# A change to a kernel

A Trainium2 kernel in Tile for eight cores. Each change is traced through the code before it is run; then its result is given, and at the end why.

## The inputs

From the reference program:

~~~python
kernel_name = 'mk_macaron_d1_jaxref_r8_874bb7'
~~~

The reference program's inputs, by name, type and shape, before any split over the cores:

~~~text
L0_attn_x: bfloat16 [4, 512, 128]
L0_attn_attn_W: bfloat16 [128, 256]
L0_attn_attn_b: bfloat16 [256]
L0_attn_freq_W: bfloat16 [256, 64]
L0_attn_freq_b: bfloat16 [64]
L0_attn_out_W: bfloat16 [128, 128]
L0_attn_out_b: bfloat16 [128]
L0_attn_proj_W: bfloat16 [128, 128]
L0_attn_proj_b: bfloat16 [128]
L0_attn_identity: bfloat16 [128]
L0_ffn_norm_weight: bfloat16 [128]
L0_ffn_router_w: bfloat16 [8, 128]
L0_ffn_router_b: bfloat16 [8]
L0_ffn_fc1_w: bfloat16 [8, 512, 128]
L0_ffn_fc1_b: bfloat16 [8, 512]
L0_ffn_fc2_w: bfloat16 [8, 128, 512]
L0_ffn_fc2_b: bfloat16 [8, 128]
~~~

## The kernel

This version passes the check below.

~~~python
import contextlib
import math
import concourse.bass as bass
from concourse import mybir
F32 = mybir.dt.float32
BF = mybir.dt.bfloat16
F16 = mybir.dt.float16
I32 = mybir.dt.int32
I16 = mybir.dt.int16
ALU = mybir.AluOpType
ACT = mybir.ActivationFunctionType
AX = mybir.AxisListType
ALL = [list(range(8))]
PASSES = 5
NJ = 16
NT1 = 17.0
TURN = 65536.0
SCALE = TURN / (2.0 * math.pi)
MAGIC = 12582912.0
def input_shard_spec():
    e8 = ("core_a", "core_b", "hbm")
    return {
        "L0_attn_x": (("core_a", "core_b"), None, None),
        "L0_ffn_fc1_w": (e8, None, None),
        "L0_ffn_fc1_b": (e8, None),
        "L0_ffn_fc2_w": (e8, None, None),
        "L0_ffn_fc2_b": (e8, None),
    }
def kernel(tc, ins, outs):
    nc = tc.nc
    x = ins["L0_attn_x"]
    V, S, G_, P = nc.vector, nc.scalar, nc.gpsimd, nc.tensor
    ET = mybir.EngineType
    LNEXP = "natural_log_exp_and_others"
    msched = contextlib.ExitStack()
    msched.enter_context(tc.manual_schedule(engines={ET.DVE, ET.PE, ET.Activation}))
    S.preload_act_table_set(LNEXP)
    with tc.sbuf_pool(name="sb", bufs=1) as sb:
        def T(name, shape, dt=F32):
            return sb.tile(shape, dt, name=name)
        def bcast(dst, src, pattern, stream, kind="repeat"):
            with tc.collective(replica_groups=ALL, shared_outs=[dst], sems=1, stream=stream) as cc:
                (recv,) = cc.sems
                inc = cc.remote_dma_broadcast_einops(dst, src, remote_sem=recv, **{kind: pattern})
                cc.wait_inc(recv, inc, acquire=[dst])
        def col(ap):
            return ap.rearrange("(p o) -> p o", o=1)
        ones = T("ones", [128, 128], BF)
        V.memset(ones[:], 1.0)
        vpid = V.partition_id()
        par = V.snap(vpid % 2)
        xa = T("xa", [128, 4, 128], BF)
        nc.sync.dma_start(out=xa[:], in_=x[0].rearrange("(p r) c -> p r c", r=4))
        wr8 = T("wr8", [8, 128], BF)
        S.dma_start(out=wr8[:], in_=ins["L0_ffn_router_w"][:, :])
        nw8 = T("nw8", [8, 128], BF)
        nc.sync.dma_start(out=nw8[:], in_=ins["L0_ffn_norm_weight"][:].partition_broadcast(8))
        nw = T("nw", [128, 1], BF)
        nc.sync.dma_start(out=nw[:], in_=col(ins["L0_ffn_norm_weight"][:]))
        f1w = T("f1w", [128, 4, 128], BF)
        S.dma_start(out=f1w[:], in_=ins["L0_ffn_fc1_w"][0].rearrange("(p k) h -> p k h", k=4))
        rb = T("rb", [128, 8], BF)
        nc.sync.dma_start(out=rb[:], in_=ins["L0_ffn_router_b"][:].partition_broadcast(128))
        f2w = T("f2w", [128, 512], BF)
        S.dma_start(out=f2w[:], in_=ins["L0_ffn_fc2_w"][0])
        aw = T("aw", [128, 256], BF)
        nc.sync.dma_start(out=aw[:], in_=ins["L0_attn_attn_W"][:, :])
        ow = T("ow", [128, 128], BF)
        nc.sync.dma_start(out=ow[:], in_=ins["L0_attn_out_W"][:, :])
        wf = T("wf", [128, 2, 64], BF)
        nc.sync.dma_start(out=wf[:], in_=ins["L0_attn_freq_W"][:, :].rearrange("(t c) f -> c t f", t=2))
        f1b = T("f1b", [128, 4], BF)
        nc.sync.dma_start(out=f1b[:], in_=ins["L0_ffn_fc1_b"][0].rearrange("(p k) -> p k", k=4))
        bq = T("bq", [128, 1], BF)
        nc.sync.dma_start(out=bq[:], in_=col(ins["L0_attn_attn_b"][0:128]))
        obc = T("obc", [128, 1], BF)
        nc.sync.dma_start(out=obc[:], in_=col(ins["L0_attn_out_b"][:]))
        idc = T("idc", [128, 1], BF)
        nc.sync.dma_start(out=idc[:], in_=col(ins["L0_attn_identity"][:]))
        fbr = T("fbr", [128, 64], BF)
        nc.sync.dma_start(out=fbr[:], in_=ins["L0_attn_freq_b"][:].partition_broadcast(128))
        f2b = T("f2b", [128, 128], BF)
        nc.sync.dma_start(out=f2b[:], in_=ins["L0_ffn_fc2_b"][0].partition_broadcast(128))
        bv = T("bv", [128, 128], BF)
        nc.sync.dma_start(out=bv[:], in_=ins["L0_attn_attn_b"][128:256].partition_broadcast(128))
        obr = T("obr", [128, 128], BF)
        nc.sync.dma_start(out=obr[:], in_=ins["L0_attn_out_b"][:].partition_broadcast(128))
        pw = T("pw", [128, 128], BF)
        nc.sync.dma_start(out=pw[:], in_=ins["L0_attn_proj_W"][:, :])
        pbr = T("pbr", [128, 128], BF)
        nc.sync.dma_start(out=pbr[:], in_=ins["L0_attn_proj_b"][:].partition_broadcast(128))
        idb = T("idb", [128, 128], BF)
        G_.memset(idb[:], 0.0)
        G_.affine_select(out=idb[:], in_=idb[:], compare_op=ALU.not_equal, fill=1.0,
                         base=0, pattern=[[-1, 128]], channel_multiplier=1)
        id8 = T("id8", [8, 8])
        cen = T("cen", [128, 128], BF)
        nwf = T("nwf", [128, 1])
        f1bf = T("f1bf", [128, 4])
        eps10 = T("eps10", [128, 1])
        eps5 = T("eps5", [128, 1])
        on1 = ones[:]
        row1 = ones[0:1, :]
        wn8 = T("wn8", [8, 128])
        wsum = T("wsum", [8, 2])
        wc8 = T("wc8", [8, 128])
        class Banks:
            def __init__(self, name):
                self.pool = tc.psum_pool(name=name, bufs=1, reuse_waits="tile")
                self.ps = self.pool.__enter__()
            def r(self):
                return self.ps.tile([128, 512], F32, name="r", bufs=2)
            def tr(self, n=128):
                return self.r()[:, 0:n // 2].bitcast(BF)
            def one(self, name):
                return self.ps.tile([128, 512], F32, name=name)
            def close(self):
                self.pool.__exit__(None, None, None)
        B = Banks("psm")
        wrT = T("wrT", [128, 8])
        x0b = T("x0b", [128, 2, 128], BF)
        def stats(tag, xin, mul, eps):
            st = T("st" + tag, [128, 2, 6])
            mv = T("mv" + tag, [128, 2, 2])
            bs = T("bs" + tag, [128, 2])
            rs = T("rs" + tag, [128, 2])
            for t in range(2):
                V.bn_stats(out=st[:, t, :], in_=xin[t])
            for t in range(2):
                V.bn_aggr(out=mv[:, t, :], in_=st[:, t, :])
            S.activation(out=bs[:], in_=mv[:, :, 1], func=ACT.Ln, scale=mul, bias=eps[:, 0:1])
            S.activation(out=rs[:], in_=bs[:], func=ACT.Exp, scale=-0.5)
            return mv, rs
        def front(tag, xin, mv, rs, xt, lbank, tbank, early):
            pk = T("pk" + tag, [128, 16])
            src = lbank[:, 0:16].rearrange("p (t e) -> p t e", t=2)
            xn = T("xn" + tag, [128, 2, 128], BF)
            xall = [T("xall%d" % t + tag, [128, 8, 128], BF) for t in range(2)]
            xTb = [T("xTb%d" % t + tag, [128, 128], BF) for t in range(2)]
            pxn = [None, None]
            def norm(t):
                V.tensor_scalar(out=xn[:, t, :], in0=xin[t], scalar1=mv[:, t, 0:1],
                                scalar2=rs[:, t:t + 1], op0=ALU.subtract, op1=ALU.mult)
            def turn(t):
                pxn[t] = tbank(t)
                return P.transpose(pxn[t], xn[:, t, :], idb[:])
            def send(t):
                V.tensor_copy(xTb[t][:], pxn[t])
                bcast(xall[t][:], xTb[t][:], "R p f -> S p R f", "x%d" % t)
            def logits():
                for t in range(2):
                    l = P.matmul(src[:, t, :], lhsT=xt[t], rhs=wrT[:], start=True, stop=True)
                return l
            lg = T("lg" + tag, [128, 2, 8])
            nmx = T("nmx" + tag, [128, 2])
            ex = T("ex" + tag, [128, 2, 8])
            sm = T("sm" + tag, [128, 2])
            rsm = T("rsm" + tag, [128, 2])
            p = T("p" + tag, [128, 8, 2])
            if early:
                norm(0)
                turn(0)
                norm(1)
                turn(1)
                S.activation(out=e18[:], in_=q18[:], func=ACT.Exp)
                V.tensor_copy(wrT[:], pr)
                V.tensor_copy(nwf[:], nw[:])
                send(0)
                send(1)
                f1trans()
                lastp = logits()
                f2p = f2trans()
                V.tensor_scalar(out=cen[:], in0=idb[:], scalar1=-1.0 / 128, scalar2=None, op0=ALU.add)
            else:
                logits()
            for t in range(2):
                V.scalar_tensor_tensor(out=lg[:, t, :], in0=src[:, t, :], scalar=rs[:, t:t + 1], in1=rb[:],
                                       op0=ALU.mult, op1=ALU.add)
            V.tensor_reduce(out=nmx[:], in_=lg[:], axis=AX.X, op=ALU.max, negate=True)
            if early:
                V.tensor_copy(f2T[:].rearrange("p k f -> p (k f)"), f2p)
            else:
                norm(0)
                norm(1)
                turn(0)
                lastp = turn(1)
            for t in range(2):
                laste = S.activation(out=ex[:, t, :], in_=lg[:, t, :], func=ACT.Exp, bias=nmx[:, t:t + 1])
            V.tensor_reduce(out=sm[:], in_=ex[:], axis=AX.X, op=ALU.add)
            if not early:
                send(0)
            V.reciprocal(out=rsm[:], in_=sm[:])
            lastv = V.tensor_tensor(out=p[:].rearrange("p e t -> p t e"), in0=ex[:],
                                    in1=rsm[:].unsqueeze(2).to_broadcast([128, 2, 8]), op=ALU.mult)
            bcast(pk[:].rearrange("p (r t) -> p r t", t=2), p[:], "R p S t -> S p R t", "z", "rearrange")
            if not early:
                send(1)
            return p, pk, xall, ex, (lastv, laste, lastp)
        x0s = [x0b[:, t, :] for t in range(2)]
        xtA = T("xtA", [128, 256])
        f1T = T("f1T", [128, 4, 128], BF)
        f2T = T("f2T", [128, 4, 128], BF)
        w3 = T("w3", [128, 384], BF)
        wqm = T("wqm", [128, 256], BF)
        wqf, wmf, wvc = wqm[:, 0:128], wqm[:, 128:256], w3[:, 256:384]
        bqf = T("bqf", [128, 128])
        bru = T("bru", [128, 128], BF)
        idr = T("idr", [128, 128], BF)
        win = T("win", [128, 256], BF)
        wf2 = wf[:].rearrange("c t f -> c (t f)")
        i18 = T("i18", [128, 18])
        jp1 = i18[:, 1:17]
        q18 = T("q18", [128, 18])
        r18 = T("r18", [128, 18])
        e18 = T("e18", [128, 18])
        d17 = T("d17", [128, 17])
        dw = T("dw", [128, 16])
        def search(tag, pk, fill):
            bank = B.one("pc")
            pc = bank[:, 0:64]
            thr, lo, w, base = e18[:, 1:17], None, None, None
            for it in range(PASSES):
                def tl(name, n=1):
                    return T("%s%d" % (name, it) + tag, [128, n])
                mk = T("mk%d" % (it % 2) + tag, [128, 16, NJ], BF)
                V.tensor_tensor(out=mk[:], in0=pk[:].unsqueeze(2).to_broadcast([128, 16, NJ]),
                                in1=thr.unsqueeze(1).to_broadcast([128, 16, NJ]), op=ALU.is_ge)
                warm((18, 8, 4, 4, 4)[it], bank[:, 128:256])
                for g in range(4):
                    P.matmul(pc, lhsT=on1, rhs=mk[:, 4 * g:4 * g + 4, :], start=(g == 0), stop=(g == 3))
                if 0 < it < PASSES - 1:
                    wq, base = tl("wq"), tl("base", NJ)
                    V.tensor_scalar(out=wq[:], in0=w[:], scalar1=1.0 / NT1, scalar2=None, op0=ALU.mult)
                    V.scalar_tensor_tensor(out=base[:], in0=jp1, scalar=wq[:, 0:1], in1=lo[:].to_broadcast([128, NJ]),
                                           op0=ALU.mult, op1=ALU.add)
                fill(it)
                cn = tl("cn", NJ)
                V.tensor_reduce(out=cn[:], in_=pc.rearrange("p (i j) -> p j i", i=4), axis=AX.X, op=ALU.add)
                jk, nlo = tl("jk", NJ), tl("lo")
                if it == 0:
                    jk2, nw = tl("jk2", NJ), tl("w")
                    V.scalar_tensor_tensor(out=jk[:], in0=cn[:], scalar=256.0, in1=dw[:],
                                           op0=ALU.is_ge, op1=ALU.mult, accum_out=nw[:])
                    V.scalar_tensor_tensor(out=jk2[:], in0=cn[:], scalar=256.0, in1=d17[:, 0:16],
                                           op0=ALU.is_ge, op1=ALU.mult, accum_out=nlo[:])
                    nthr = tl("thr", NJ)
                    V.scalar_tensor_tensor(out=nthr[:], in0=jp1, scalar=nw[:, 0:1], in1=nlo[:].to_broadcast([128, NJ]),
                                           op0=ALU.mult, op1=ALU.add)
                    w = nw
                else:
                    n = tl("n")
                    V.tensor_scalar(out=jk[:], in0=cn[:], scalar1=256.0, scalar2=None, op0=ALU.is_ge,
                                    op1=ALU.add, accum_out=n[:])
                    if it < PASSES - 1:
                        nthr = tl("thr", NJ)
                        V.scalar_tensor_tensor(out=nthr[:], in0=w[:].to_broadcast([128, NJ]), scalar=n[:, 0:1],
                                               in1=base[:], op0=ALU.mult, op1=ALU.add)
                    V.scalar_tensor_tensor(out=nlo[:], in0=n[:], scalar=w[:, 0:1], in1=lo[:],
                                           op0=ALU.mult, op1=ALU.add)
                    if it < PASSES - 1:
                        w = wq
                lo, thr = nlo, nthr[:]
                yield
            gk = T("gk" + tag, [128, 16], BF)
            V.scalar_tensor_tensor(out=gk[:], in0=pk[:], scalar=lo[:, 0:1], in1=pk[:], op0=ALU.is_ge, op1=ALU.mult)
            gr = T("gr" + tag, [128, 8, 2], BF)
            bcast(gr[:], gk[:].rearrange("p (r t) -> p r t", t=2), "R p S t -> S p R t", "g", "rearrange")
            gkf = T("gkf" + tag, [128, 16])
            V.tensor_copy(gkf[:], gk[:])
            yield gkf, gr
        def ffn(tag, xall, pk, fill):
            hTs = [T("hT%d" % t + tag, [128, 4, 1024], BF) for t in range(2)]
            pys = {}
            def fc1(n):
                t, k = n // 4, n % 4
                ph = B.ps.tile([128, 1024], F32, name="ph", bufs=2)
                for hf in range(2):
                    P.matmul(ph[:, hf * 512:(hf + 1) * 512], lhsT=f1T[:, k, :],
                             rhs=xall[t][:, hf * 4:(hf + 1) * 4, :], start=True, stop=True)
                return S.activation(out=hTs[t][:, k, :], in_=ph[:], func=ACT.Gelu, bias=f1bf[:, k:k + 1])
            def fc2(t, ks):
                gs = (1, 0)
                if ks[0] == 0:
                    if t == 1:
                        ph = B.ps.tile([128, 1024], F32, name="ph", bufs=2)
                    for g in gs:
                        b = B.r()[:] if t == 0 else ph[:, g * 512:(g + 1) * 512]
                        pys[t, g] = b.rearrange("p (r f) -> p r f", r=4)
                        P.matmul(pys[t, g], lhsT=row1, rhs=f2b[0:1].unsqueeze(1).to_broadcast([1, 4, 128]),
                                 start=True, stop=False)
                for k in ks:
                    for g in gs:
                        for i in range(4):
                            r = 4 * g + i
                            P.matmul(pys[t, g][:, i, :], lhsT=hTs[t][:, k, r * 128:(r + 1) * 128], rhs=f2T[:, k, :],
                                     start=False, stop=(k == 3 and i == 3))
            yes = [T("ye%d" % t + tag, [128, 8, 128], BF) for t in range(2)]
            yr = [T("yr%d" % t + tag, [128, 8, 128], BF) for t in range(2)]
            def gated(t, g, eng):
                gv = gkf[:].rearrange("p (r t) -> p r t", t=2)[:, 4 * g:4 * g + 4, t]
                if eng is V:
                    V.tensor_tensor(out=yes[t][:, 4 * g:4 * g + 4, :], in0=pys[t, g],
                                    in1=gv.unsqueeze(2).to_broadcast([128, 4, 128]), op=ALU.mult)
                else:
                    for i in range(4):
                        S.activation(out=yes[t][:, 4 * g + i, :], in_=pys[t, g][:, i, :], func=ACT.Copy,
                                     scale=gv[:, i:i + 1])
            def send(t):
                bcast(yr[t][:], yes[t][:], "R p S f -> S p R f", "y%d" % t, "rearrange")
            sr = search(tag, pk, fill)
            fc1(0)
            fc1(1)
            next(sr)
            fc1(2)
            next(sr)
            fc1(3)
            fc2(0, (0,))
            fc1(4)
            next(sr)
            fc2(0, (1,))
            fc1(5)
            fc2(0, (2,))
            next(sr)
            fc1(6)
            fc2(0, (3,))
            last = fc1(7)
            next(sr)
            fc2(1, (0, 1, 2))
            gkf, gr = next(sr)
            fc2(1, (3,))
            gated(0, 1, V)
            gated(0, 0, V)
            send(0)
            gsum = T("gsum" + tag, [128, 2])
            g2 = T("g2" + tag, [128, 2])
            rg = T("rg" + tag, [128, 2])
            V.tensor_reduce(out=gsum[:], in_=gr[:].rearrange("p e t -> p t e"), axis=AX.X, op=ALU.add)
            V.tensor_scalar(out=g2[:], in0=gsum[:], scalar1=1e-9, scalar2=2.0, op0=ALU.max, op1=ALU.mult)
            V.reciprocal(out=rg[:], in_=g2[:])
            gated(1, 1, S)
            gated(1, 0, V)
            send(1)
            fill(PASSES)
            warm(24, B.one("pw"))
            return yr, rg
        def combine(t, yr, po):
            for e in range(8):
                P.matmul(po, lhsT=idb[:], rhs=yr[t][:, e, :], start=(e == 0), stop=(e == 7))
        def residual(out, po, rg, t, xin):
            V.scalar_tensor_tensor(out=out, in0=po, scalar=rg[:, t:t + 1], in1=xin, op0=ALU.mult, op1=ALU.add)
        def warm(n, bank):
            for _ in range(n):
                P.matmul(bank[:, 0:128], lhsT=on1, rhs=on1, start=True, stop=True)
        wb = B.ps.tile([128, 1024], F32, name="ph", bufs=2)
        warm(21, wb)
        V.memset(eps10[:], 1e-10)
        V.memset(eps5[:], 1e-5)
        G_.iota(i18[:], pattern=[[1, 18]], base=0, channel_multiplier=0, allow_small_or_imprecise_dtypes=True)
        G_.tensor_scalar(out=q18[:], in0=i18[:], scalar1=-1.0, scalar2=16.0, op0=ALU.mult, op1=ALU.add)
        G_.tensor_scalar(out=r18[:], in0=q18[:], scalar1=10.0, scalar2=0.0, op0=ALU.subtract, op1=ALU.max)
        G_.tensor_tensor(out=r18[:], in0=r18[:], in1=r18[:], op=ALU.mult)
        G_.tensor_scalar(out=r18[:], in0=r18[:], scalar1=-3.1, scalar2=None, op0=ALU.mult)
        G_.tensor_scalar(out=q18[:], in0=q18[:], scalar1=-0.5, scalar2=None, op0=ALU.mult)
        G_.tensor_tensor(out=q18[:], in0=q18[:], in1=r18[:], op=ALU.add)
        V.tensor_copy(x0b[:], xa[:].rearrange("p (k r) c -> p k r c", r=2)[:, :, bass.ds(par, 1), :]
                      .rearrange("p k o c -> p k (o c)"))
        pxt = B.tr(256)
        for t in range(2):
            P.transpose(pxt[:, t * 128:(t + 1) * 128], x0s[t], idb[:])
        warm(13, wb)
        S.copy(xtA[:], pxt)
        V.tensor_copy(id8[:], idb[0:8, 0:8])
        mvA, rsA = stats("fA", x0s, 1.0 + 1e-5, eps10)
        V.scalar_tensor_tensor(out=wn8[:], in0=wr8[:], scalar=1.0, in1=nw8[:], op0=ALU.mult, op1=ALU.mult,
                               accum_out=wsum[:, 0:1])
        V.tensor_scalar(out=wsum[:, 1:2], in0=wsum[:, 0:1], scalar1=1.0 / 128, scalar2=None, op0=ALU.mult)
        V.tensor_scalar(out=wc8[:], in0=wn8[:], scalar1=wsum[:, 1:2], scalar2=None, op0=ALU.subtract)
        pr = B.one("pc")[:, 0:8]
        P.transpose(pr, wc8[:], id8[:])
        def f1trans():
            pt = B.one("pc")[:, 0:256].bitcast(BF)
            for k in range(4):
                P.transpose(pt[:, k * 128:(k + 1) * 128], f1w[:, k, :], idb[:])
            S.activation(out=f1T[:].rearrange("p k f -> p (k f)"), in_=pt, func=ACT.Copy, scale=nwf[:, 0:1])
        def f2trans():
            pt = B.tr(512)
            for k in range(4):
                P.transpose(pt[:, k * 128:(k + 1) * 128], f2w[:].rearrange("p (f k) -> p f k", k=4)[:, :, k], idb[:])
            return pt
        pA, pkA, xallA, exA, _ = front("A", x0s, mvA, rsA, [xtA[:, 0:128], xtA[:, 128:256]], B.one("pw"),
                                       lambda t: B.tr(), True)
        pair = vpid // 2
        src01 = [V.snap(9 - 9 * par + 2 * pair), V.snap(7 * par + 2 * pair + 1)]
        gdum = T("gdum", [128, 1])
        S.activation(out=gdum[:], in_=exA[:, 1, 0:1], func=ACT.Gelu)
        V.tensor_tensor(out=d17[:], in0=e18[:, 1:18], in1=e18[:, 0:17], op=ALU.subtract)
        V.tensor_copy(f1bf[:], f1b[:])
        V.tensor_tensor(out=dw[:], in0=d17[:, 1:17], in1=d17[:, 0:16], op=ALU.subtract)
        p3 = B.r()
        P.matmul(p3[:, 0:128], lhsT=aw[:, 0:128], rhs=cen[:], start=True, stop=True)
        P.matmul(p3[:, 128:256], lhsT=ow[:], rhs=idb[:], start=True, stop=True)
        P.matmul(p3[:, 256:384], lhsT=cen[:], rhs=aw[:, 128:256], start=True, stop=True)
        V.tensor_scalar(out=dw[:], in0=dw[:], scalar1=1.001 / NT1, scalar2=None, op0=ALU.mult)
        warm(10, wb)
        tot = T("tot", [128, 128])
        hib = T("hib", [128, 128], BF)
        e4 = T("e4", [128, 2])
        shm = T("shm", [128, 128], BF)
        xid = T("xid", [128, 130], BF)
        win0 = T("win0", [128, 128], BF)
        pbs = []
        def fill(it):
            pb = pbs[0] if pbs else None
            if it == 0:
                pb = B.one("pw")
                pbs.append(pb)
                P.matmul(pb[:, 0:128], lhsT=bq[:].to_broadcast([128, 128]), rhs=wf2, start=True, stop=True)
                P.matmul(pb[:, 128:256], lhsT=obc[:].to_broadcast([128, 128]), rhs=wf2, start=True, stop=True)
                P.matmul(pb[:, 256:320], lhsT=idc[:].to_broadcast([128, 128]), rhs=wf[:, 0, :], start=True, stop=True)
                V.tensor_copy(w3[:], p3[:, 0:384])
            elif it == 1:
                V.memset(idr[:], 0.0)
                V.tensor_scalar(out=bqf[:], in0=pb[:, 0:128], scalar1=SCALE, scalar2=None, op0=ALU.mult)
                V.tensor_scalar(out=tot[:, 0:64], in0=fbr[:], scalar1=SCALE, scalar2=None, op0=ALU.mult)
            elif it == 2:
                V.tensor_scalar(out=bru[:], in0=pb[:, 128:256], scalar1=SCALE, scalar2=None, op0=ALU.mult)
                V.tensor_scalar(out=tot[:, 64:128], in0=fbr[:], scalar1=SCALE, scalar2=TURN / 4, op0=ALU.mult, op1=ALU.add)
            elif it == 3:
                V.tensor_scalar(out=idr[0:1].rearrange("p (h f) -> p h f", h=2),
                                in0=pb[0:1, 256:320].unsqueeze(1).to_broadcast([1, 2, 64]), scalar1=SCALE, scalar2=None,
                                op0=ALU.mult)
                V.tensor_copy(hib[:], tot[:])
            elif it == 4:
                V.tensor_copy(idr[64:65, :], tot[64:65, :])
                V.tensor_tensor(out=idr[96:97, :], in0=tot[96:97, :], in1=hib[96:97, :], op=ALU.subtract)
            elif it == 5:
                p2 = B.one("pc")
                for h in range(2):
                    P.matmul(p2[:, h * 128:(h + 1) * 128], lhsT=w3[:, h * 128:(h + 1) * 128], rhs=wf2, start=True, stop=True)
                V.tensor_scalar(out=wqm[:], in0=p2[:, 0:256], scalar1=SCALE, scalar2=None, op0=ALU.mult)
                V.memset(idr[32:33, :], MAGIC)
                V.memset(e4[:], 0.0)
                V.memset(xid[:], 0.0)
                V.memset(e4[0:1, 0:1], 1.0)
                for i in range(1, 4):
                    V.memset(e4[32 * i:32 * i + 1, 0:2], 1.0)
                V.tensor_copy(xid[:, 1:129], idb[:])
                for h in range(2):
                    V.tensor_scalar(out=win[:, h * 128:(h + 1) * 128], in0=ones[:], scalar1=e4[:, h:h + 1], scalar2=None,
                                    op0=ALU.mult)
                V.tensor_copy(shm[:], xid[:, bass.ds(par, 128)])
                V.tensor_copy(win0[:], win[:, bass.ds(127 + par, 128)])
        yrA, rgA = ffn("A", xallA, pkA, fill)
        S.preload_act_table_set(LNEXP)
        x1 = T("x1", [128, 2, 128])
        x1b = T("x1b", [128, 2, 128], BF)
        x1T = T("x1T", [128, 256], BF)
        ua0 = T("ua0", [128, 2, 64], BF)
        ub0 = T("ub0", [128, 2, 2, 64], BF)
        uall = T("uall", [128, 2, 8, 64], BF)
        vv = T("vv", [128, 2, 128])
        st = T("sta", [128, 2, 6])
        mv = T("mva", [128, 2, 2])
        bs = T("bsa", [128, 2])
        rs = T("rsa", [128, 2])
        pus, pos = [None, None], [None, None]
        for t in range(2):
            pos[t] = B.r()[:, 0:128]
            combine(t, yrA, pos[t])
            residual(x1b[:, t, :], pos[t], rgA, t, x0b[:, t, :])
            pt = B.one("pw" if t else "pc")[:, 0:64].bitcast(BF)
            P.transpose(pt, x1b[:, t, :], idb[:])
            S.copy(x1T[:, t * 128:(t + 1) * 128], pt)
            V.bn_stats(out=st[:, t, :], in_=x1b[:, t, :])
            V.bn_aggr(out=mv[:, t, :], in_=st[:, t, :])
            S.activation(out=bs[:, t:t + 1], in_=mv[:, t, 1:2], func=ACT.Ln, bias=eps5[:, 0:1])
            S.activation(out=rs[:, t:t + 1], in_=bs[:, t:t + 1], func=ACT.Exp, scale=-0.5)
            pu = B.ps.tile([128, 1024], F32, name="ph", bufs=2)
            pus[t] = pu
            P.matmul(pu[:, 0:128], lhsT=x1T[:, t * 128:(t + 1) * 128], rhs=wqf, start=True, stop=True)
            P.matmul(pu[:, 512:640], lhsT=x1T[:, t * 128:(t + 1) * 128], rhs=wvc, start=True, stop=True)
            V.scalar_tensor_tensor(out=ua0[:, t, :], in0=pu[:, 0:64], scalar=rs[:, t:t + 1], in1=bqf[:, 0:64],
                                   op0=ALU.mult, op1=ALU.add)
            bcast(uall[:, t], ua0[:, t, :], "R p f -> S p R f", "u%d" % t)
            if t == 0:
                warm(8, B.one("pc"))
                residual(x1[:, 0, :], pos[0], rgA, 0, x0b[:, 0, :])
        for t in range(2):
            V.scalar_tensor_tensor(out=ub0[:, t], in0=pus[t][:, 64:128].unsqueeze(1).to_broadcast([128, 2, 64]),
                                   scalar=rs[:, t:t + 1], in1=bqf[:, 64:128].unsqueeze(1).to_broadcast([128, 2, 64]),
                                   op0=ALU.mult, op1=ALU.add)
        residual(x1[:, 1, :], pos[1], rgA, 1, x0b[:, 1, :])
        for t in range(2):
            V.scalar_tensor_tensor(out=vv[:, t, :], in0=pus[t][:, 512:640], scalar=rs[:, t:t + 1], in1=bv[:],
                                   op0=ALU.mult, op1=ALU.add)
        sdum = T("sdum", [128, 1])
        S.activation(out=sdum[:], in_=rs[:, 0:1], func=ACT.Sin, scale=1e-6)
        msched.close()
        B.close()
        xd = T("xd", [128, 2, 128])
        xl = T("xl", [128, 2, 128])
        def upper(a, t):
            return a[:, t, :].bitcast(BF).rearrange("p (n two) -> p n two", two=2)[:, :, 1]
        for t in range(2):
            G_.tensor_tensor(out=xd[:, t, :], in0=x1[:, t, :], in1=upper(x1, t), op=ALU.subtract)
            G_.tensor_tensor(out=xl[:, t, :], in0=xd[:, t, :], in1=upper(xd, t), op=ALU.subtract)
        uap = T("uap", [128, 2, 2, 64], BF)
        upr = uall[:].rearrange("p t r f -> p (t r) f")
        for t in range(2):
            V.tensor_copy(uap[:, t], upr[:, bass.ds(src01[t], 1), :].to_broadcast([128, 2, 64]))
        def half(u, a):
            return u[:, a].rearrange("p d f -> p (d f)")
        pse_pool = tc.psum_pool(name="pse", bufs=1, reuse_waits="tile")
        pse = pse_pool.__enter__()
        U, D, R, pzz, ppx, ppt = ([None, None] for _ in range(6))
        xt2 = [T("xt2%d" % t, [128, 128]) for t in range(2)]
        nxt = [None, None]
        def const(step, t):
            pf = pse.tile([128, 128], F32, name="pf%d" % t, bufs=2)[:]
            if step == 0:
                w = win0[:] if t == 0 else win[:, 128:256]
            else:
                sh = (1 - t) if step == 1 else 1 << (step - 2)
                w = win[:, 128 - sh:256 - sh]
            P.matmul(pf, lhsT=idr[:], rhs=w, start=True, stop=False)
            nxt[t] = pf
        yT = T("yT", [128, 2, 128], BF)
        with tc.manual_schedule(engines={ET.PE, ET.Activation, ET.DVE}):
            for t in range(2):
                const(0, t)
            for step in range(9):
                newU, newD = [None, None], [None, None]
                for t in range(2):
                    pf = nxt[t]
                    if step == 0:
                        P.matmul(pf, lhsT=half(ub0, t), rhs=idb[:], start=False, stop=False)
                        P.matmul(pf, lhsT=half(uap, t), rhs=(shm if t == 0 else idb)[:], start=False, stop=True)
                    else:
                        src, sh = (1 - t, 1 - t) if step == 1 else (t, 1 << (step - 2))
                        P.matmul(pf, lhsT=half(U[t], 1), rhs=D[t][:], start=False, stop=False)
                        P.matmul(pf[:, sh:128], lhsT=half(U[src], 0), rhs=D[src][:, 0:128 - sh], start=False, stop=True)
                    zz = pse.tile([128, 128], F32, name="zz%d" % t)[:]
                    P.matmul(zz, lhsT=row1, rhs=obr[0:1, :], start=True, stop=False)
                    uu = pse.tile([128, 128], F32, name="uu%d" % t)[:]
                    P.matmul(uu, lhsT=row1, rhs=(bru if step < 8 else pbr)[0:1, :], start=True, stop=False)
                    if step == 8:
                        for a in (x1, xd, xl):
                            P.matmul(uu, lhsT=idb[:], rhs=upper(a, t), start=False, stop=False)
                    s = sb.tile([128, 128], BF, name="s%d" % t, bufs=2)
                    low = pf.bitcast(I16).rearrange("p (n two) -> p n two", two=2)[:, :, 0]
                    lsin = S.activation(out=s[:], in_=low, func=ACT.Sin, scale=2.0 * math.pi / TURN * (1.0 - 2e-7))
                    P.matmul(zz, lhsT=s[:], rhs=ow[:], start=False, stop=True)
                    pzz[t] = zz
                    if step < 8:
                        P.matmul(uu, lhsT=s[:], rhs=wmf, start=False, stop=True)
                        const(step + 1, t)
                        us = sb.tile([128, 2, 2, 64], BF, name="us%d" % t, bufs=2)
                        S.copy(us[:], uu.rearrange("p (a f) -> p a f", a=2).unsqueeze(2).to_broadcast([128, 2, 2, 64]))
                        newU[t] = us
                    else:
                        ppx[t] = uu
                    m = sb.tile([128, 1], F32, name="m%d" % t, bufs=2)
                    V.tensor_reduce(out=m[:], in_=zz, axis=AX.X, op=ALU.max, apply_absolute_value=True)
                    me = sb.tile([128, 1], F32, name="me%d" % t, bufs=2)
                    V.tensor_scalar(out=me[:], in0=m[:], scalar1=1e-6, scalar2=None, op0=ALU.add)
                    r = sb.tile([128, 1], F32, name="r%d" % t, bufs=2)
                    V.reciprocal(out=r[:], in_=me[:])
                    R[t] = r
                    if step < 8:
                        d = sb.tile([128, 128], BF, name="d%d" % t, bufs=2)
                        V.tensor_scalar(out=d[:], in0=idb[:], scalar1=r[:, 0:1], scalar2=None, op0=ALU.mult)
                        newD[t] = d
                    else:
                        yy = T("yy%d" % t, [128, 128], BF)
                        V.scalar_tensor_tensor(out=yy[:], in0=zz, scalar=r[:, 0:1], in1=vv[:, t, :],
                                               op0=ALU.mult, op1=ALU.mult)
                        pzz[t] = yy
                U, D = newU, newD
            S.preload_act_table_set(LNEXP)
            pyt = [None, None]
            for t in range(2):
                ppt[t] = pse.tile([128, 128], F32, name="pf%d" % t, bufs=2)[:]
                P.matmul(ppt[t], lhsT=pbr[0:1, :], rhs=row1, start=True, stop=False)
                for a in (x1, xd, xl):
                    P.matmul(ppt[t], lhsT=upper(a, t), rhs=idb[:], start=False, stop=False)
                pyt[t] = pse.tile([128, 128], F32, name="pf%d" % t, bufs=2)[:, 0:64].bitcast(BF)
                P.transpose(pyt[t], pzz[t][:], idb[:])
            for t in range(2):
                S.copy(yT[:, t, :], pyt[t])
                P.matmul(ppx[t], lhsT=yT[:, t, :], rhs=pw[:], start=False, stop=True)
                P.matmul(ppt[t], lhsT=pw[:], rhs=yT[:, t, :], start=False, stop=True)
            for t in range(2):
                S.copy(xt2[t][:], ppt[t])
            mvB, rsB = stats("fB", ppx, 1.0 + 1e-5, eps10)
            pB, pkB, xallB, exB, lastsB = front("B", ppx, mvB, rsB, [xt2[0][:], xt2[1][:]],
                                                pse.tile([128, 128], F32, name="zz0"),
                                                lambda t: pse.tile([128, 128], F32, name="pf%d" % t, bufs=2)[:, 0:64].bitcast(BF),
                                                False)
        x2 = T("x2", [128, 2, 128])
        with tc.issue_after(lastsB[1].ins):
            for t in range(2):
                S.copy(x2[:, t, :], ppx[t])
        gdum2 = T("gdum2", [128, 1])
        S.activation(out=gdum2[:], in_=exB[:, 1, 0:1], func=ACT.Gelu)
        pse_pool.__exit__(None, None, None)
        B = Banks("psn")
        x3 = T("x3", [128, 2, 128], BF)
        with tc.manual_schedule(engines={ET.DVE, ET.PE, ET.Activation}):
            yrB, rgB = ffn("B", xallB, pkB, lambda it: None)
            for t in range(2):
                po = B.r()[:, 0:128]
                combine(t, yrB, po)
                residual(x3[:, t, :], po, rgB, t, x2[:, t, :])
        B.close()
        ov = outs[0].rearrange("b (p k r) c -> p b k (r c)", k=2, r=2)
        for t in range(2):
            every = T("every%d" % t, [128, 8, 128], BF)
            bcast(every[:], x3[:, t, :], "R p f -> S p R f", "o%d" % t)
            ev = every[:].rearrange("p (b r) c -> p b (r c)", r=2)
            for h in range(2):
                (nc.sync if h else nc.scalar).dma_start(out=ov[:, 2 * h:2 * h + 2, t, :], in_=ev[:, 2 * h:2 * h + 2])
~~~

## The check

Each version is built for the chip and then run in the instruction-level simulator with its race detector on. The run must end, and the outputs must be finite and agree with the reference within bounds. A version can fail by a data race, a semaphore race, a deadlock, NaN or inf, wrong values, a read of memory that it has not written, or a refusal by the build. The simulator fills memory that was never written with NaN and refuses most reads of bytes that still belong to an earlier tile. Tile gives a tile its slot at its first write; tiles of one tag take their slots in the order in which the code first writes them, while other ready work may be reordered; a deadlock over slots is found when the kernel is built.

## Change 1, to the kernel above

~~~diff
--- before.py
+++ after.py
@@ -24,7 +24,6 @@
         "L0_ffn_fc1_w": (e8, None, None),
         "L0_ffn_fc1_b": (e8, None),
         "L0_ffn_fc2_w": (e8, None, None),
-        "L0_ffn_fc2_b": (e8, None),
     }
 def kernel(tc, ins, outs):
     nc = tc.nc
@@ -79,8 +78,8 @@
         nc.sync.dma_start(out=idc[:], in_=col(ins["L0_attn_identity"][:]))
         fbr = T("fbr", [128, 64], BF)
         nc.sync.dma_start(out=fbr[:], in_=ins["L0_attn_freq_b"][:].partition_broadcast(128))
-        f2b = T("f2b", [128, 128], BF)
-        nc.sync.dma_start(out=f2b[:], in_=ins["L0_ffn_fc2_b"][0].partition_broadcast(128))
+        f2b = T("f2b", [8, 128], BF)
+        nc.sync.dma_start(out=f2b[:], in_=ins["L0_ffn_fc2_b"][:, :])
         bv = T("bv", [128, 128], BF)
         nc.sync.dma_start(out=bv[:], in_=ins["L0_attn_attn_b"][128:256].partition_broadcast(128))
         obr = T("obr", [128, 128], BF)
@@ -225,7 +224,7 @@
                 mk = T("mk%d" % (it % 2) + tag, [128, 16, NJ], BF)
                 V.tensor_tensor(out=mk[:], in0=pk[:].unsqueeze(2).to_broadcast([128, 16, NJ]),
                                 in1=thr.unsqueeze(1).to_broadcast([128, 16, NJ]), op=ALU.is_ge)
-                warm((18, 8, 4, 4, 4)[it], bank[:, 128:256])
+                warm((18, 8, 0, 0, 0)[it], bank[:, 128:256])
                 for g in range(4):
                     P.matmul(pc, lhsT=on1, rhs=mk[:, 4 * g:4 * g + 4, :], start=(g == 0), stop=(g == 3))
                 if 0 < it < PASSES - 1:
@@ -278,33 +277,20 @@
                     P.matmul(ph[:, hf * 512:(hf + 1) * 512], lhsT=f1T[:, k, :],
                              rhs=xall[t][:, hf * 4:(hf + 1) * 4, :], start=True, stop=True)
                 return S.activation(out=hTs[t][:, k, :], in_=ph[:], func=ACT.Gelu, bias=f1bf[:, k:k + 1])
-            def fc2(t, ks):
-                gs = (1, 0)
-                if ks[0] == 0:
-                    if t == 1:
-                        ph = B.ps.tile([128, 1024], F32, name="ph", bufs=2)
-                    for g in gs:
-                        b = B.r()[:] if t == 0 else ph[:, g * 512:(g + 1) * 512]
-                        pys[t, g] = b.rearrange("p (r f) -> p r f", r=4)
-                        P.matmul(pys[t, g], lhsT=row1, rhs=f2b[0:1].unsqueeze(1).to_broadcast([1, 4, 128]),
-                                 start=True, stop=False)
-                for k in ks:
-                    for g in gs:
-                        for i in range(4):
-                            r = 4 * g + i
-                            P.matmul(pys[t, g][:, i, :], lhsT=hTs[t][:, k, r * 128:(r + 1) * 128], rhs=f2T[:, k, :],
-                                     start=False, stop=(k == 3 and i == 3))
+            def fc2(t, k):
+                if k == 0:
+                    pys[t] = [B.r() for g in range(2)]
+                for g in range(2):
+                    for i in range(4):
+                        r = 4 * g + i
+                        P.matmul(pys[t][g][:, i * 128:(i + 1) * 128], lhsT=hTs[t][:, k, r * 128:(r + 1) * 128],
+                                 rhs=f2T[:, k, :], start=(k == 0 and i == 0), stop=(k == 3 and i == 3))
             yes = [T("ye%d" % t + tag, [128, 8, 128], BF) for t in range(2)]
             yr = [T("yr%d" % t + tag, [128, 8, 128], BF) for t in range(2)]
-            def gated(t, g, eng):
-                gv = gkf[:].rearrange("p (r t) -> p r t", t=2)[:, 4 * g:4 * g + 4, t]
-                if eng is V:
-                    V.tensor_tensor(out=yes[t][:, 4 * g:4 * g + 4, :], in0=pys[t, g],
-                                    in1=gv.unsqueeze(2).to_broadcast([128, 4, 128]), op=ALU.mult)
-                else:
-                    for i in range(4):
-                        S.activation(out=yes[t][:, 4 * g + i, :], in_=pys[t, g][:, i, :], func=ACT.Copy,
-                                     scale=gv[:, i:i + 1])
+            def quarter(t, g):
+                return yes[t][:, 4 * g:4 * g + 4, :], pys[t][g][:].rearrange("p (r f) -> p r f", r=4)
+            def gv(t, g):
+                return gkf[:].rearrange("p (r t) -> p r t", t=2)[:, 4 * g:4 * g + 4, t]
             def send(t):
                 bcast(yr[t][:], yes[t][:], "R p S f -> S p R f", "y%d" % t, "rearrange")
             sr = search(tag, pk, fill)
@@ -314,38 +300,54 @@
             fc1(2)
             next(sr)
             fc1(3)
-            fc2(0, (0,))
+            fc2(0, 0)
             fc1(4)
+            fc2(0, 1)
             next(sr)
-            fc2(0, (1,))
+            fc2(0, 2)
             fc1(5)
-            fc2(0, (2,))
+            fc2(0, 3)
+            fc1(6)
             next(sr)
-            fc1(6)
-            fc2(0, (3,))
+            for g in range(2):
+                dst, src = quarter(0, g)
+                V.tensor_copy(dst, src)
+            send(0)
+            fc2(1, 0)
             last = fc1(7)
+            fc2(1, 1)
             next(sr)
-            fc2(1, (0, 1, 2))
+            fc2(1, 2)
             gkf, gr = next(sr)
-            fc2(1, (3,))
-            gated(0, 1, V)
-            gated(0, 0, V)
-            send(0)
+            fc2(1, 3)
+            dst, src = quarter(1, 0)
+            for i in range(4):
+                S.activation(out=dst[:, i, :], in_=src[:, i, :], func=ACT.Copy, scale=gv(1, 0)[:, i:i + 1])
+            dst, src = quarter(1, 1)
+            V.tensor_tensor(out=dst, in0=src, in1=gv(1, 1).unsqueeze(2).to_broadcast([128, 4, 128]), op=ALU.mult)
+            send(1)
+            dg = T("dg" + tag, [128, 2, 128, 4], BF)
+            for h in range(2):
+                V.tensor_tensor(out=dg[:, h], in0=i8[:],
+                                in1=gr[:, 4 * h:4 * h + 4, 0].unsqueeze(1).to_broadcast([128, 128, 4]), op=ALU.mult)
+            pg = B.tr(256)[0:8]
+            for t in range(2):
+                P.transpose(pg[:, t * 128:(t + 1) * 128], gr[:, :, t], idb[:])
+            grT = T("grT" + tag, [8, 256], BF)
+            V.tensor_copy(grT[:], pg)
             gsum = T("gsum" + tag, [128, 2])
             g2 = T("g2" + tag, [128, 2])
             rg = T("rg" + tag, [128, 2])
             V.tensor_reduce(out=gsum[:], in_=gr[:].rearrange("p e t -> p t e"), axis=AX.X, op=ALU.add)
             V.tensor_scalar(out=g2[:], in0=gsum[:], scalar1=1e-9, scalar2=2.0, op0=ALU.max, op1=ALU.mult)
             V.reciprocal(out=rg[:], in_=g2[:])
-            gated(1, 1, S)
-            gated(1, 0, V)
-            send(1)
+            def combine(t, po):
+                P.matmul(po, lhsT=grT[:, t * 128:(t + 1) * 128], rhs=f2b[:], start=True, stop=False)
+                for e in range(8):
+                    P.matmul(po, lhsT=(idb[:] if t else dg[:, e // 4, :, e % 4]), rhs=yr[t][:, e, :],
+                             start=False, stop=(e == 7))
             fill(PASSES)
-            warm(24, B.one("pw"))
-            return yr, rg
-        def combine(t, yr, po):
-            for e in range(8):
-                P.matmul(po, lhsT=idb[:], rhs=yr[t][:, e, :], start=(e == 0), stop=(e == 7))
+            return combine, rg
         def residual(out, po, rg, t, xin):
             V.scalar_tensor_tensor(out=out, in0=po, scalar=rg[:, t:t + 1], in1=xin, op0=ALU.mult, op1=ALU.add)
         def warm(n, bank):
@@ -396,11 +398,12 @@
         V.tensor_tensor(out=d17[:], in0=e18[:, 1:18], in1=e18[:, 0:17], op=ALU.subtract)
         V.tensor_copy(f1bf[:], f1b[:])
         V.tensor_tensor(out=dw[:], in0=d17[:, 1:17], in1=d17[:, 0:16], op=ALU.subtract)
-        p3 = B.r()
+        p3 = B.one("pw")
         P.matmul(p3[:, 0:128], lhsT=aw[:, 0:128], rhs=cen[:], start=True, stop=True)
         P.matmul(p3[:, 128:256], lhsT=ow[:], rhs=idb[:], start=True, stop=True)
         P.matmul(p3[:, 256:384], lhsT=cen[:], rhs=aw[:, 128:256], start=True, stop=True)
         V.tensor_scalar(out=dw[:], in0=dw[:], scalar1=1.001 / NT1, scalar2=None, op0=ALU.mult)
+        V.tensor_copy(w3[:], p3[:, 0:384])
         warm(10, wb)
         tot = T("tot", [128, 128])
         hib = T("hib", [128, 128], BF)
@@ -412,45 +415,48 @@
         def fill(it):
             pb = pbs[0] if pbs else None
             if it == 0:
+                V.memset(scl[:], SCALE)
+            elif it == 1:
                 pb = B.one("pw")
                 pbs.append(pb)
                 P.matmul(pb[:, 0:128], lhsT=bq[:].to_broadcast([128, 128]), rhs=wf2, start=True, stop=True)
                 P.matmul(pb[:, 128:256], lhsT=obc[:].to_broadcast([128, 128]), rhs=wf2, start=True, stop=True)
                 P.matmul(pb[:, 256:320], lhsT=idc[:].to_broadcast([128, 128]), rhs=wf[:, 0, :], start=True, stop=True)
-                V.tensor_copy(w3[:], p3[:, 0:384])
-            elif it == 1:
-                V.memset(idr[:], 0.0)
+            elif it == 2:
                 V.tensor_scalar(out=bqf[:], in0=pb[:, 0:128], scalar1=SCALE, scalar2=None, op0=ALU.mult)
-                V.tensor_scalar(out=tot[:, 0:64], in0=fbr[:], scalar1=SCALE, scalar2=None, op0=ALU.mult)
-            elif it == 2:
+            elif it == 3:
                 V.tensor_scalar(out=bru[:], in0=pb[:, 128:256], scalar1=SCALE, scalar2=None, op0=ALU.mult)
-                V.tensor_scalar(out=tot[:, 64:128], in0=fbr[:], scalar1=SCALE, scalar2=TURN / 4, op0=ALU.mult, op1=ALU.add)
-            elif it == 3:
+            elif it == 4:
                 V.tensor_scalar(out=idr[0:1].rearrange("p (h f) -> p h f", h=2),
                                 in0=pb[0:1, 256:320].unsqueeze(1).to_broadcast([1, 2, 64]), scalar1=SCALE, scalar2=None,
                                 op0=ALU.mult)
-                V.tensor_copy(hib[:], tot[:])
-            elif it == 4:
-                V.tensor_copy(idr[64:65, :], tot[64:65, :])
-                V.tensor_tensor(out=idr[96:97, :], in0=tot[96:97, :], in1=hib[96:97, :], op=ALU.subtract)
             elif it == 5:
-                p2 = B.one("pc")
+                p2 = B.one("pw")
                 for h in range(2):
                     P.matmul(p2[:, h * 128:(h + 1) * 128], lhsT=w3[:, h * 128:(h + 1) * 128], rhs=wf2, start=True, stop=True)
                 V.tensor_scalar(out=wqm[:], in0=p2[:, 0:256], scalar1=SCALE, scalar2=None, op0=ALU.mult)
-                V.memset(idr[32:33, :], MAGIC)
-                V.memset(e4[:], 0.0)
-                V.memset(xid[:], 0.0)
-                V.memset(e4[0:1, 0:1], 1.0)
-                for i in range(1, 4):
-                    V.memset(e4[32 * i:32 * i + 1, 0:2], 1.0)
-                V.tensor_copy(xid[:, 1:129], idb[:])
-                for h in range(2):
-                    V.tensor_scalar(out=win[:, h * 128:(h + 1) * 128], in0=ones[:], scalar1=e4[:, h:h + 1], scalar2=None,
-                                    op0=ALU.mult)
                 V.tensor_copy(shm[:], xid[:, bass.ds(par, 128)])
                 V.tensor_copy(win0[:], win[:, bass.ds(127 + par, 128)])
-        yrA, rgA = ffn("A", xallA, pkA, fill)
+        i8 = T("i8", [128, 128, 4], BF)
+        scl = T("scl", [128, 1])
+        G_.memset(idr[:], 0.0)
+        G_.memset(idr[32:33, :], MAGIC)
+        G_.memset(e4[:], 0.0)
+        G_.memset(e4[0:1, 0:1], 1.0)
+        for i in range(1, 4):
+            G_.memset(e4[32 * i:32 * i + 1, 0:2], 1.0)
+        G_.memset(xid[:], 0.0)
+        G_.tensor_scalar(out=tot[:, 0:64], in0=fbr[:], scalar1=scl[:, 0:1], scalar2=None, op0=ALU.mult)
+        G_.tensor_scalar(out=tot[:, 64:128], in0=fbr[:], scalar1=scl[:, 0:1], scalar2=TURN / 4, op0=ALU.mult, op1=ALU.add)
+        G_.tensor_copy(hib[:], tot[:])
+        G_.tensor_copy(idr[64:65, :], hib[64:65, :])
+        G_.tensor_tensor(out=idr[96:97, :], in0=tot[96:97, :], in1=hib[96:97, :], op=ALU.subtract)
+        G_.tensor_copy(xid[:, 1:129], idb[:])
+        for h in range(2):
+            G_.tensor_scalar(out=win[:, h * 128:(h + 1) * 128], in0=ones[:], scalar1=e4[:, h:h + 1], scalar2=None,
+                             op0=ALU.mult)
+        G_.tensor_copy(i8[:], idb[:].unsqueeze(2).to_broadcast([128, 128, 4]))
+        combineA, rgA = ffn("A", xallA, pkA, fill)
         S.preload_act_table_set(LNEXP)
         x1 = T("x1", [128, 2, 128])
         x1b = T("x1b", [128, 2, 128], BF)
@@ -466,7 +472,7 @@
         pus, pos = [None, None], [None, None]
         for t in range(2):
             pos[t] = B.r()[:, 0:128]
-            combine(t, yrA, pos[t])
+            combineA(t, pos[t])
             residual(x1b[:, t, :], pos[t], rgA, t, x0b[:, t, :])
             pt = B.one("pw" if t else "pc")[:, 0:64].bitcast(BF)
             P.transpose(pt, x1b[:, t, :], idb[:])
@@ -606,10 +612,10 @@
         B = Banks("psn")
         x3 = T("x3", [128, 2, 128], BF)
         with tc.manual_schedule(engines={ET.DVE, ET.PE, ET.Activation}):
-            yrB, rgB = ffn("B", xallB, pkB, lambda it: None)
+            combineB, rgB = ffn("B", xallB, pkB, lambda it: None)
             for t in range(2):
                 po = B.r()[:, 0:128]
-                combine(t, yrB, po)
+                combineB(t, po)
                 residual(x3[:, t, :], po, rgB, t, x2[:, t, :])
         B.close()
         ov = outs[0].rearrange("b (p k r) c -> p b k (r c)", k=2, r=2)
~~~

### Trace

**Step 1. The hunks.**
- Spec: `L0_ffn_fc2_b` leaves the shard list, so each core gets the whole array.
- `f2b`: now `[8, 128]`, loaded from `[:, :]`.
- `search`: the warm counts for passes 2 to 4 become 0.
- `fc2`: the bias matmul goes; accumulators are two `r` tiles per `t`; `start=(k == 0 and i == 0)`.
- `gated` is replaced by `quarter` and `gv`.
- `ffn` schedule: `t=0` is copied ungated and sent early; `t=1` is gated at the source; new tiles `dg`, `grT`, `pg`; `combine` becomes a closure.
- `p3` moves from `r` to `pw`, and the `w3` copy moves up.
- `fill`: the cases are shifted, `scl` is set in case 0, `p2` moves to `pw`.
- New GpSimd block for `idr`, `e4`, `xid`, `tot`, `hib`, `win`, `i8`.
- Both callers use the returned `combineA` and `combineB`.

**Step 2. Bias load.** With the spec line gone, is `[:, :]` eight rows? The old code sharded the leading axis over eight cores and took index `[0]`, so the whole is 8 x 128. It matches `f2b`, and bias row e belongs to expert e.

**Step 3. `fc2` accumulation.** Four groups share a bank, and only i=0 at k=0 has `start`. At k=0, i=0 on `pys[0][0]` clears the bits of the bank and writes columns 0 to 127. For i=1, columns 128 to 255 find the bit clear and overwrite. At k=2, i=3 adds to columns 384 to 511, and at k=3, i=3 the group stops. The Trainium skill's PSUM page allows exactly this idiom: `first_mm` only on the first matmul issued in the bank, later groups on disjoint columns. The old bias matmul that used to open the bank is therefore not needed for clearing.

**Step 4. `r` slots.** Do the two `r` slots close a wait cycle? From `ffn` on, the order of first writes is `pys[0]` twice, `pys[1]` twice, `pg`, `pos[0]`, `pos[1]`. `p3` no longer takes one. `fc2(0, 0)` needs `f2p` released, which is read in `front` by the `f2T` copy, earlier on DVE. `fc2(1, 0)` waits for the two `V.tensor_copy(dst, src)`, which wait for `fc2(0, 3)`, earlier on PE. `pg` waits for the four ACT copies or the DVE product of `pys[1]`, both after `fc2(1, 3)` and before the transposes need them. `pos[1]` waits for a slot freed by `V.tensor_copy(grT[:], pg)` or the `pys[1]` readers. No edge runs backward on a manual engine.

**Step 5. `fc2` inputs.** `fc2(1, 0)` now precedes `fc1(7)`. It reads `hTs[1][:, 0, :]`, written by `fc1(4)`. `fc2(1, 1)` reads what `fc1(5)` wrote, `fc2(1, 2)` needs `fc1(6)`, and `fc2(1, 3)` needs `fc1(7)`; each is issued earlier.

**Step 6. `pw` and `pc`.** `pw` is written in turn as the logits bank, `p3`, `pb`, `p2`, then `pt` for t=1. `p3` waits for the two `lg` reads, earlier on DVE. `pb` in case 1 waits for the `w3` copy, which now precedes the search. `p2` in case 5 waits for the case 4 read of `pb[0:1, 256:320]`, which is traced earlier. `pc` stays with the search bank until its last reduce. The chain stays in one direction.

**Step 7. Gating arithmetic.** For t=0, `dg[p, h, f, j] = i8[p, f, j] * gr[p, 4h+j, 0]`, with `i8[p, f, j] = idb[p, f]`. For e=5, the lhsT is `dg[:, 1, :, 1]`, a diagonal holding `gr[:, 5, 0]`, so the product is the gate times `yr[0][:, 5, :]`. For t=1, the gate is already in `yes[1]` and `idb` is used. The bias is `grT.T @ f2b`, that is, the sum over e of gate times bias row, for both t. `pg` is `[8, 256]`, and each transpose of `gr[:, :, t]` fills 128 unit-step columns. The algebra equals the old form.

**Step 8. Search warm counts.** `warm(0, ...)` emits nothing, and `start=(g == 0)` opens `pc` by itself.

**Step 9. GpSimd operands.** All operands of the new block are SBUF tiles, so the ban on PSUM is kept. Start partitions are 0, 32, 64 and 96. `idr` rows 32, 64 and 96 follow the whole-tile memset, and DVE writes row 0 in case 4. `hib` feeds row 64 in bf16, the same rounding as a cast of `tot`. `e4`, `xid`, `win` and `i8` each have their writer before their reader.

**Step 10. Who writes `scl`?** The reads are:

`G_.tensor_scalar(out=tot[:, 0:64], in0=fbr[:], scalar1=scl[:, 0:1], ...)`

and the same operand for `tot[:, 64:128]`. The only write is `V.memset(scl[:], SCALE)`, inside `fill` under `if it == 0`. `fill(0)` is reached from `search`, at the first `next(sr)`, inside `ffn("A", xallA, pkA, fill)`. That call stands after the whole `G_` block.

The tile itself is made by `scl = T("scl", [128, 1])` just ahead of the block, which writes nothing; Python's closure resolves the name when `fill` runs, so no name error hides the matter.

**Step 11. Could the tracker put the memset first?** Dependencies come from the access history at trace time. When the `G_.tensor_scalar` is traced, `scl` has no writer, so no read-after-write edge is made. When the memset is traced, it finds an earlier reader and gets a write-after-read edge: it is ordered behind the reads. GpSimd is not in the manual list, yet reordering of ready work cannot cross that edge. So on every schedule the two reads meet bytes never written.

**Step 12. Where it goes.** If the read were let through, `tot` would be NaN, then `hib`, `idr` rows 64 and 96, then every `const` matmul with `lhsT=idr[:]`. There is no other writer of `scl`; a search of the printed lines gives only the memset in case 0.

**Step 13. Remaining places.** `pb` is `pbs[0]` from case 2 on, after case 1 appended it; no case reads it while `None`. `fill` for B is the empty lambda. `dgB` reads `i8`, long since written. Added SBUF is about 1 KiB for `i8`, 2 KiB for each `dg` and 512 bytes for each `grT`, with `scl` small beside them; the total is not formed here.

**Step 14. Weighing.** The PSUM slots, the accumulation bits and the gate algebra close. One fault stands and is certain: GpSimd reads `scl` ahead of its only write, in program order. It should be met as a read of unwritten memory; NaN further on would be its consequence, and a builder complaint about a tile without a slot is the lesser alternative.

Verdict before the run: it reads memory that it has not written, or goes out of bounds (chance of passing: 4 in 100).

### Result

The version read memory that it had not written, or went out of bounds.

~~~text
concourse.bass_interp.WorkerFailure: Worker process crashed during simulation: 2 (exit code 1), 3 (exit code 1), 4 (exit code 1), 5 (exit code 1), 6 (exit code 1), 8 (exit code 1)
Worker 2 raised RuntimeError: Attempt to read data for sbuf tensor scl_333 (id: 78) accessed memory that's uninitialized
(The other workers' errors are in this exception's `raised`, and on stderr.)
~~~

## Trying a fix

Steps 10 and 11 found this fault: `scl_333` (id 78), which worker 2 reports as uninitialized, is the tile `scl`, read by the GpSimd products into `tot` before its only memset. The memset must precede those reads; GpSimd can issue it at the top of its block.

~~~diff
--- before.py
+++ after.py
@@ -415,7 +415,5 @@
         def fill(it):
             pb = pbs[0] if pbs else None
-            if it == 0:
-                V.memset(scl[:], SCALE)
-            elif it == 1:
+            if it == 1:
                 pb = B.one("pw")
                 pbs.append(pb)
@@ -440,4 +438,5 @@
         i8 = T("i8", [128, 128, 4], BF)
         scl = T("scl", [128, 1])
+        G_.memset(scl[:], SCALE)
         G_.memset(idr[:], 0.0)
         G_.memset(idr[32:33, :], MAGIC)
~~~

The memset is traced before both reads of `scl`, so each read gains a dependency on it. The block then waits on nothing that `ffn` produces, and the patch adds no tile. The risk is a second fault hidden by the early crash: the four groups per bank in `fc2`, the strided `dg` operands, or the earlier send of `yr[0]`. The recount finds each of them consistent, so a pass is likely. Chance of passing: 85 in 100.

The patched version passed the check.

The pass confirms that the early memset closes the uninitialized read; the patched version was not run on a chip. It cures the fault: both reads of `scl` now have a producer. It adds no wait on DVE and gives up nothing of the change but the DVE memset in case 0, which moves to GpSimd. An immediate `scalar1=SCALE` in both `tot` lines is another place to mend. The two hunks were tested only together.

## Why change 1 failed

The deciding rule is how Tile tracks a tile's accesses: dependencies follow the order in which instructions are traced, so a read traced before every write has no producer to wait for. Before the change the factor was the immediate `scalar1=SCALE`, so no tile needed a writer.

A chip would be harmed too (not run): GpSimd would multiply `fbr` by whatever those bytes held, and `tot`, `hib` and rows 64 and 96 of `idr` would carry it into every `const` matmul. Only partitions 64 and 96 of `scl` reach `idr`, so leftovers equal to `SCALE` there would hide it. A `freq_b` of zeros would hide it too if those leftovers were finite.

The trace in hindsight. The verdict before the run was right. Steps 10 and 11 decided it, and both hold.

Recounted: `i8` is 128 x 4 x 2 = 1024 bytes per partition, `dg` 2048; e=5 gives `dg[:, 1, :, 1]`; `fc1(4)` to `fc1(7)` feed `hTs[1]` blocks 0 to 3.

Step 14's lesser alternative, a builder complaint, is settled: the simulation was reached. That also settles the slot orders of steps 4 and 6, since a deadlock over slots would have stopped the build. Steps 3 and 7 are not settled by the first run, which crashed; the patched version keeps those lines unchanged and passes, which bears them out.

To carry over. When an immediate is replaced by a one-column scalar tile, or constant setup is moved to another place, find the tile's first write in traced order, following closures and generators to the call that runs them, and check that it precedes every read.
